# A change to a kernel

A Trainium2 kernel in raw Bass. Each change is traced through the code before it is run; then its result is given, and at the end why.

## The inputs

The reference program's inputs, by name, type and shape:

~~~text
x: float32 [8, 1024, 256]
adj: float32 [8, 1024, 1024]
L0_gnn_W: float32 [256, 512]
L1_gnn_Wv: float32 [256, 256]
L1_gnn_bv: float32 [256]
L1_gnn_aw: float32 [512, 1]
L1_gnn_ab: float32 [1]
L1_gnn_Wk: float32 [3, 256, 256]
L1_gnn_bk: float32 [3, 256]
L2_gnn_W1: float32 [256, 256]
L2_gnn_b1: float32 [256]
L2_gnn_W2: float32 [256, 256]
L2_gnn_b2: float32 [256]
L2_gnn_W3: float32 [256, 256]
L2_gnn_b3: float32 [256]
L3_gnn_Wq: float32 [256, 256]
L3_gnn_bq: float32 [256]
L3_gnn_Wk: float32 [256, 256]
L3_gnn_bk: float32 [256]
L3_gnn_Wv: float32 [256, 256]
L3_gnn_bv: float32 [256]
L3_gnn_Wo: float32 [256, 256]
L3_gnn_bo: float32 [256]
~~~

## The kernel

This version passes the check below. Parts that the changes do not touch are left out, as marked.

~~~python
from contextlib import ExitStack
import concourse.bass as bass
from concourse import mybir
F32 = mybir.dt.float32
F32R = mybir.dt.float32r
ALU = mybir.AluOpType
ACT = mybir.ActivationFunctionType
AX = mybir.AxisListType
P = 128
def build_program(nc: bass.Bass, d: dict, out: bass.AP):
    B, N, F = d["x"].shape
    NT = N // P
    FT = F // P
    HALVES = N // 512
    TPH = NT // HALVES
    H = 8
    HD = F // H
    G = P // HD
    UNITS = NT * H
    EPS_DEG, EPS_ROW, EPS_LN = 1e-6, 1e-12, 1e-5
    SLOPE = 0.2
    LAG = 2
    QSCALE = 2.0 * HD ** -0.5
    STACK = 3 * HD
    COPIES = 2 * G * HALVES
    W_L0X, W_L0G, W_K0, W_K1, W_K2, W_G1, W_G2, W_G3, W_Q, W_K, W_V, W_O = range(12)
    BLOCKS = NT // 2
    PAIRS = NT // 2
    x_units = lambda layer, half: [("x", layer, half, ft) for ft in range(FT)]
    halves_of = lambda name, t: [(name, t, half) for half in range(HALVES)]
    adj_units = lambda *js: sum([halves_of("adj", j) for j in js], [])
    TP_L0 = adj_units(0, 1) + x_units(0, 0) + adj_units(2, 3) + x_units(0, 1) + adj_units(4, 5, 6, 7)
    TP_L1 = x_units(1, 0) + x_units(1, 1) + [("al", t) for t in range(NT)]
    TP_ORDER = TP_L0 + TP_L1 + sum([x_units(layer, half) for layer in (2, 3) for half in range(HALVES)], [])
    tp = {unit: n for n, unit in enumerate(TP_ORDER)}
    TP_UNITS = len(TP_ORDER)
    def banks_of(n, unit):
        if n < len(TP_L0):
            return ((4, 5, 2, 3)[n % 4],)
        if unit[0] == "al":
            return ((6, 7), (4, 5))[unit[1] % 2]
        return (4 + n % 2,)
    BANKS = [banks_of(n, unit) for n, unit in enumerate(TP_ORDER)]
    FREED = [max([m + 1 for m in range(n) if set(BANKS[m]) & set(BANKS[n])], default=0) for n in range(TP_UNITS)]
    QK = [(1, 0, 0), (1, 1, 0), (0, 0, 0), (1, 0, 1), (1, 1, 1), (0, 1, 0), (0, 0, 1), (0, 1, 1)]
    PR_ORDER = ([("g", k) for k in range(PAIRS)] + [("layer 0", t) for t in range(NT)] +
                [("sj", 0), ("si", 0), ("v", 0), ("v", 1), ("sj", 1)] + [("v", k) for k in range(2, PAIRS)] + [("si", 1)] +
                [("z", k) for k in range(PAIRS)] + [("h", t) for t in range(NT)] +
                [(f"conv {c}", k) for c in range(3) for k in range(PAIRS)] +
                [("qk", part) for part in QK] + [("values", k) for k in range(PAIRS)])
    pr = {unit: n for n, unit in enumerate(PR_ORDER)}
    PR_UNITS = len(PR_ORDER)
    x_d = d["x"].rearrange("b (t p) f -> b p t f", p=P)
    adj_d = d["adj"].rearrange("b (t p) m -> b t p m", p=P)
    out_d = out.rearrange("b (t p) f -> b t p f", p=P)
    x3_d = nc.dram_tensor("x3_spill", [NT, P, F], F32, kind="Internal").ap()
    t_d = nc.dram_tensor("t_spill", [2, NT, P, N], F32, kind="Internal").ap()
    with ExitStack() as ctx:
        def sb(name, shape, dt=F32, stack=ctx):
            return stack.enter_context(nc.sbuf_tensor(name, shape, dt))
        def sem(name):
            return ctx.enter_context(nc.semaphore(name))
# ... lines 63 to 79 left out
        xn = sb("xn", [P, NT, F])
# ... lines 81 to 112 left out
        ctx.enter_context(nc.sbuf_tensor("t_area", [P, 2 * NT * N], F32))
# ... lines 114 to 127 left out
        ctx.enter_context(nc.sbuf_tensor("u_area", [P, 4 * NT * F], F32))
# ... lines 129 to 137 left out
            qk0_hi = sb("qk0_hi", [P, 2, N], F32R, s)
# ... lines 139 to 141 left out
        ctx.enter_context(nc.sbuf_tensor("r_area", [P, 4 * N], F32))
        ps = ctx.enter_context(nc.psum_tensor("ps", [P, 8, 512], F32))
        ACC, TP, PR = 0, 4, 6
# ... lines 145 to 148 left out
        def p_half(u, half):
            if half == 0:
                return pt_0[:, u % P0SLOTS, :, :]
            k = (u + P1SLOTS - 2) % P1SLOTS
            return pt_1[:, k, :, :] if k < P1SLOTS - 2 else pt_2[:, k - (P1SLOTS - 2), :, :]
# ... lines 154 to 171 left out
        pr_full = sem("pr_full")
        pr_act = sem("pr_act")
        pr_free = sem("pr_free")
# ... lines 175 to 191 left out
        var_ready = sem("var_ready")
        rstd_ready = sem("rstd_ready")
        neg_mean = sem("neg_mean")
        xr_biased = sem("xr_biased")
        shift_ready = sem("shift_ready")
        ln_done = sem("ln_done")
        spilled = sem("spilled")
        qk_hi = sem("qk_hi")
        stacked = [sem(f"stacked{g}") for g in range(G)]
        copies_full = sem("copies_full")
        copies_act = sem("copies_act")
        copies_dve = sem("copies_dve")
        s_full = sem("s_full")
# ... lines 205 to 221 left out
        def tp_bank(n):
            return ps[:, BANKS[n][0], :]
        def nth(b, per, n):
            return b * per + n
        def qk_place(part, staged, kept):
            ft, m, half = part
            return (staged[:, m * N + half * 512:m * N + (half + 1) * 512] if ft == 1 else
                    kept[:, m, half * 512:(half + 1) * 512])
        def copies_place(n):
            h, m, half = n // 4, n // 2 % 2, n % 2
            return (q_stack, k_stack)[m][0:STACK, h, half * 512:(half + 1) * 512]
        def tp_x(layer, half):
            return tp["x", layer, half, 0]
        def tp_a(layer, j):
            return tp["adj", j, 0]
        def al_pair(t):
            first = BANKS[tp["al", t]][0]
            return ps[:, first:first + 2, :].rearrange("p h (j i) -> p (h j) i", i=P)
        AF_L0, AF_P2, AF_C1, AF_C2, AF_C3, AF_PER = 0, NT, 2 * NT, 2 * NT + 4, 2 * NT + 8, 3 * NT + 8
        U_G, U_V, U_Z, U_C, U_PER = 0, 4, 4 + PAIRS, 4 + 2 * PAIRS, 4 + 5 * PAIRS
        LN_PER = 4 * NT
        block = ctx.enter_context(nc.Block())
        @block.sync
        def _(sp):
# ... lines 246 to 264 left out
            for h in range(2):
                sp.dma_start(xn[:, TPH * h:TPH * (h + 1), :], x_d[0, :, TPH * h:TPH * (h + 1), :]).then_inc(x_in[h], 16)
            for t in range(NT):
                sp.dma_start(adjn[:, t, :], adj_d[0, t]).then_inc(adj_in[t], 16)
            def element(b, last):
# ... lines 270 to 275 left out
                    at = slice(2 * k * P, 2 * (k + 1) * P)
                    sp.wait_ge(acc_full, nth(b, AF_PER, AF_P2 + 2 * k + 2))
                    for n, kept in enumerate((t_hi, t_lo)):
                        sp.dma_start(f32(kept[:, :, at]), t_d[n, :, :, at].rearrange("j p n -> p j n")).then_inc(t_in[k], 16)
                for t in range(NT):
                    sp.wait_ge(ln_done, nth(b, LN_PER, 2 * NT + t + 1))
                    sp.dma_start(x3_d[t], xn[:, t, :]).then_inc(spilled, 16)
                for g in range(G):
                    rows = slice(HD * g, HD * (g + 1))
                    for n in range(2):
                        if g == 0:
                            sp.wait_ge(pr_free, nth(b, PR_UNITS, pr["qk", (1, n, 1)] + 1))
                        at = slice(n * N, (n + 1) * N)
                        hi, lo = f32(u_hi[rows, at]), f32(u_lo[rows, at])
                        stack = q_stack if n == 0 else k_stack
                        for part, src in enumerate((hi, hi, lo) if n == 0 else (lo, hi, hi)):
                            sp.dma_start(f32(stack[HD * part:HD * (part + 1), G + g, :]), src).then_inc(stacked[g], 16)
                for g in range(G):
                    sp.wait_ge(stacked[g], nth(b, 16 * 6, 16 * 6))
                for t in range(NT):
                    if t == 0:
                        sp.wait_ge(spilled, nth(b, 16 * NT, 16 * NT))
                    if t >= 2:
                        store(b, t - 2)
                        sp.wait_ge(out_done[t % 2], nth(b, 8 * NT, 16 * (t // 2)))
                    sp.dma_start(xr[:, t % 2, :], x3_d[t]).then_inc(xr_in[t % 2], 16)
                    if not last:
                        sp.wait_ge(masked, nth(b, UNITS, H * (t + 1)))
                        sp.dma_start(adjn[:, t, :], adj_d[b + 1, t]).then_inc(adj_in[t], 16)
                if not last:
                    sp.wait_ge(ctx_done, nth(b, 2 * NT, 2 * NT))
                    for h in range(2):
                        sp.dma_start(xn[:, TPH * h:TPH * (h + 1), :],
                                     x_d[b + 1, :, TPH * h:TPH * (h + 1), :]).then_inc(x_in[h], 16)
                store(b, NT - 2)
                store(b, NT - 1)
# ... lines 312 to 314 left out
            def store(b, t):
                sp.wait_ge(ln_done, nth(b, LN_PER, 3 * NT + t + 1))
                sp.dma_start(out_d[b, t], xr[:, t % 2, :]).then_inc(out_done[t % 2], 16)
# ... lines 318 to 320 left out
        SET_LOADS = 16 * (1 + 1 + 3 + 5 + 2 + 2 + 4 + 4)
# ... lines 322 to 331 left out
            def layer_norm(b, layer):
                for t in range(NT):
                    norm_tile(b, layer, t)
            def norm_tile(b, layer, t):
                k = t % 4
                pool.wait_ge(stat_ready, nth(b, LN_PER, layer * NT + t + 1))
                pool.tensor_tensor(vare[:, k:k + 1], mv[:, k, 1:2], eps_ln[:, :], ALU.add).then_inc(var_ready, 1)
                pool.tensor_tensor(nmean[:, k:k + 1], zero[:, :], mv[:, k, 0:1], ALU.subtract).then_inc(neg_mean, 1)
                pool.wait_ge(var_ready, nth(b, LN_PER, layer * NT + t + 1))
                pool.tensor_tensor(rstd[:, k:k + 1], vare[:, k:k + 1], expo[:, 0:1], ALU.pow).then_inc(rstd_ready, 1)
                pool.wait_ge(neg_mean, nth(b, LN_PER, layer * NT + t + 1))
                pool.wait_ge(rstd_ready, nth(b, LN_PER, layer * NT + t + 1))
                pool.tensor_tensor(shift[:, k:k + 1], nmean[:, k:k + 1], rstd[:, k:k + 1],
                                   ALU.mult).then_inc(shift_ready, 1)
# ... lines 346 to 367 left out
        def _(pe):
            def three(dst, a_hi, a_lo, b_hi, b_lo, first, last, check=False):
                pe.matmul(dst, a_hi, b_hi, start=first, stop=False, skip_group_check=check)
                pe.matmul(dst, a_hi, b_lo, start=False, stop=False, skip_group_check=check)
                return pe.matmul(dst, a_lo, b_hi, start=False, stop=last, skip_group_check=check)
# ... lines 373 to 403 left out
            def tp_wait(b, n):
                if FREED[n]:
                    pe.wait_ge(tp_free, nth(b, TP_UNITS, FREED[n]))
            def transpose_x_half(b, layer, half):
                n = tp_x(layer, half)
                if layer == 0:
                    pe.wait_ge(x_in[half], nth(b, 16, 16))
                else:
                    pe.wait_ge(ln_done, nth(b, LN_PER, (layer - 1) * NT + TPH * (half + 1)))
                for ft in range(FT):
                    tp_wait(b, n)
                    for t in range(TPH):
                        last = pe.transpose(tp_bank(n)[:, t * P:(t + 1) * P],
                                            xn[:, TPH * half + t, ft * P:(ft + 1) * P], ident)
                    last.then_inc(tp_full, 1)
                    n += 1
            def transpose_adj(b, layer, j):
                for half in range(HALVES):
                    n = tp_a(layer, j) + half
                    tp_wait(b, n)
                    for t in range(TPH):
                        i = TPH * half + t
                        if layer == 0 and j == 0:
                            pe.wait_ge(adj_in[i], nth(b, 16, 16))
                        last = pe.transpose(tp_bank(n)[:, t * P:(t + 1) * P],
                                            adjn[:, i, j * P:(j + 1) * P], ident)
                    last.then_inc(tp_full, 1)
            def transpose_alpha(b, t):
                pe.wait_ge(al_ready, nth(b, NT, t + 1))
                if t == 0:
                    pe.wait_ge(pr_free, nth(b, PR_UNITS, pr["si", 1] + 1))
                tp_wait(b, tp["al", t])
                for j in range(NT):
                    last = pe.transpose(al_pair(t)[:, j, :], al(t)[:, j * P:(j + 1) * P], ident)
                last.then_inc(tp_full, 1)
            def project(dst, w, rows, a_hi=xt_hi, a_lo=xt_lo):
                for ft in range(FT):
                    last = three(dst, a_hi[:, ft, rows * P:(rows + 1) * P], a_lo[:, ft, rows * P:(rows + 1) * P],
                                 w_hi[:, w, ft, :], w_lo[:, w, ft, :], ft == 0, ft == FT - 1)
                return last
            def pr_bank(b, n):
                if n >= 2 and PR_ORDER[n - 2][0] == "z":
                    pe.wait_ge(pr_act, nth(b, NT + PAIRS, NT + PR_ORDER[n - 2][1] + 1))
                elif n >= 2 and PR_ORDER[n - 2][0] == "layer 0":
                    pe.wait_ge(pr_act, nth(b, NT + PAIRS, PR_ORDER[n - 2][1] + 1))
                elif n >= 2:
                    pe.wait_ge(pr_free, nth(b, PR_UNITS, n - 1))
                return ps[:, PR + n % 2, :]
            def project_pairs(b, name, w, rows_ready, pairs=range(PAIRS)):
                for k in pairs:
                    pe.wait_ge(*rows_ready(k))
                    dst = pr_bank(b, pr[name, k])
                    for s in range(2):
                        last = project(dst[:, s * F:(s + 1) * F], w, 2 * k + s)
                    last.then_inc(pr_full, 1)
            def rows_wait(b, name, j):
                if j % 2 == 0:
                    if name == "z":
                        pe.wait_ge(u_ready, nth(b, PAIRS, j // 2 + 1))
                    else:
                        pe.wait_ge(pr_free, nth(b, PR_UNITS, pr[name, j // 2] + 1))
            def transposed_product(dst, ft, j, half, first, last):
                return three(dst, uh[:, j, ft * P:(ft + 1) * P], ul[:, j, ft * P:(ft + 1) * P],
                             t_hi[:, j, half * 512:(half + 1) * 512], t_lo[:, j, half * 512:(half + 1) * 512],
                             first, last)
            def repeated(w, ft):
                return w[:, ft, 0:1].broadcast_to([P, P])
            def si_columns(b, half):
                dst = pr_bank(b, pr["si", half])
                for t in range(TPH):
                    rows = slice((TPH * half + t) * P, (TPH * half + t + 1) * P)
                    for ft in range(FT):
                        for part in (xt_hi, xt_lo):
                            last = pe.matmul(dst[:, 2 * t:2 * t + 2], part[:, ft, rows], wsi_pair[:, ft, :],
                                             start=(ft == 0 and part is xt_hi), stop=(ft == FT - 1 and part is xt_lo))
                last.then_inc(pr_full, 1)
            def xt_wait(b, layer):
                return lambda k: (tp_free, nth(b, TP_UNITS, tp_x(layer, k // (PAIRS // 2)) + 2))
            def row_product(b, t, af):
                name, k = {AF_L0: ("g", 0), AF_P2: ("z", NT), AF_C3: ("conv 2", 2 * NT)}[af]
                if t >= 4:
                    pe.wait_ge(acc_free, nth(b, 3 * NT, k + t - 3))
                for j in range(NT):
                    if t == 0:
                        rows_wait(b, name, j)
                    if t == 0 and af == AF_L0:
                        pe.wait_ge(tp_free, nth(b, TP_UNITS, tp_a(0, j) + 2))
                    last = three(ps[:, ACC + t % 4, 0:F], t_hi[:, j, t * P:(t + 1) * P], t_lo[:, j, t * P:(t + 1) * P],
                                 uh[:, j, :], ul[:, j, :], j == 0, j == NT - 1)
                last.then_inc(acc_full, 1)
            def stack_copies(b, n):
                h, m, half = n // 4, n // 2 % 2, n % 2
                if n >= 4:
                    pe.wait_ge(copies_dve if n % 2 else copies_act, nth(b, COPIES // 2, n // 2 - 1))
                at = slice(half * 512, (half + 1) * 512)
                block = lambda k, count: placer[:, (4 * h + k) * HD:(4 * h + k + count) * HD]
                dst = ps[0:STACK, ACC + n % 4, :]
                if m == 0:
                    pe.matmul(dst, block(2, 3), qk0_hi[:, 0, at], start=True, stop=False)
                    last = pe.matmul(dst, block(0, 3), qk0_lo[:, 0, at], start=False, stop=True)
                else:
                    pe.matmul(dst, block(1, 3), qk0_hi[:, 1, at], start=True, stop=False)
                    last = pe.matmul(dst, block(3, 3), qk0_lo[:, 1, at], start=False, stop=True)
                last.then_inc(copies_full, 1)
            def scores(b, u):
                qt, h = divmod(u, H)
                if u == 0:
                    pe.wait_ge(copies_act, nth(b, COPIES // 2, COPIES // 2))
                    pe.wait_ge(copies_dve, nth(b, COPIES // 2, COPIES // 2))
                if G <= u < 2 * G:
                    pe.wait_ge(stacked[u - G], nth(b, 16 * 6, 16 * 6))
                if u >= 2:
                    pe.wait_ge(masked, nth(b, UNITS, u - 1))
                for half in range(HALVES):
                    last = pe.matmul(ps[:, 2 * (u % 2) + half, :], q_stack[0:STACK, h, qt * P:(qt + 1) * P],
                                     k_stack[0:STACK, h, half * 512:(half + 1) * 512], start=True, stop=True)
                last.then_inc(s_full, 1)
            def transpose_p(b, u):
                pe.wait_ge(exp_done, nth(b, UNITS, u + 1))
                for half in range(HALVES):
                    if u >= 1:
                        pe.wait_ge(p_dve if half == 0 else p_act, nth(b, UNITS, u))
                    for t in range(TPH):
                        last = pe.transpose(ps[:, TP + half, t * P:(t + 1) * P],
                                            r[:, u % RSLOTS, (TPH * half + t) * P:(TPH * half + t + 1) * P], ident)
                    last.then_inc(p_full, 1)
            def context(b, grp, part):
                qt, g = divmod(grp, 2)
                if part == 0:
                    pe.wait_ge(p_dve, nth(b, UNITS, G * grp + G))
                    if grp == 0:
                        pe.wait_ge(pr_free, nth(b, PR_UNITS, PR_UNITS))
                    elif g == 0:
                        pe.wait_ge(c_raw, nth(b, NT, qt))
# ... lines 538 to 546 left out
            def spread_denominators(b, qt):
                pe.wait_ge(rp_ready, nth(b, NT, qt + 1))
                if qt >= 1:
                    pe.wait_ge(h_sum, nth(b, NT, qt))
                for g in range(2):
                    for hh in range(G):
                        h = g * G + hh
                        last = pe.matmul(ps[HD * hh:HD * (hh + 1), 7, g * P:(g + 1) * P],
                                         rprow[:, qt % 2, h:h + 1].broadcast_to([P, HD]), ident[:, :],
                                         start=True, stop=True, tile_position=(0, HD * hh))
                last.then_inc(rbc_full, 1)
            def output(b, qt):
                pe.wait_ge(c_ready, nth(b, NT, qt + 1))
                for g in range(2):
                    last = three(ps[:, 7, 0:F], c_hi[:, g, :], c_lo[:, g, :], w_hi[:, W_O, g, :], w_lo[:, W_O, g, :],
                                 g == 0, g == 1)
                last.then_inc(o_full, 1)
            pe.wait_ge(set_act, 12)
            for b in range(B):
# ... lines 566 to 617 left out
                for t in range(NT):
                    project(pr_bank(b, pr["h", t])[:, 0:F], W_K0, t).then_inc(pr_full, 1)
                    row_product(b, t, AF_P2)
                    if t == NT - 3:
                        transpose_x_half(b, 2, 0)
                project_pairs(b, "conv 0", W_G1, xt_wait(b, 2), range(2))
                transpose_x_half(b, 2, 1)
                project_pairs(b, "conv 0", W_G1, xt_wait(b, 2), range(2, PAIRS))
                pe.wait_ge(acc_free, nth(b, 3 * NT, 2 * NT))
                for half in range(HALVES):
                    for k in range(BLOCKS // 2 * half, BLOCKS // 2 * (half + 1)):
                        pe.wait_ge(t_in[k], nth(b, 32, 32))
                    for ft in range(FT):
# ... lines 631 to 634 left out
                        last.then_inc(acc_full, 1)
                h_wait = lambda c: (lambda k: (h_ready, nth(b, 8, 4 * c + (2 if k < NT // 4 else 4))))
                project_pairs(b, "conv 1", W_G2, h_wait(0))
                for half in range(HALVES):
                    for ft in range(FT):
# ... lines 640 to 643 left out
                        last.then_inc(acc_full, 1)
                project_pairs(b, "conv 2", W_G3, h_wait(1))
                for t in range(NT):
                    row_product(b, t, AF_C3)
                    if t == NT - 3:
                        transpose_x_half(b, 3, 0)
                for n, (ft, m, half) in enumerate(QK):
                    if n == 3:
                        transpose_x_half(b, 3, 1)
                    pe.wait_ge(tp_free, nth(b, TP_UNITS, tp_x(3, half) + 2))
                    dst = pr_bank(b, pr["qk", (ft, m, half)])
                    cols_h, w = slice(half * 512, (half + 1) * 512), (W_Q, W_K)[m]
                    for et in range(FT):
                        last = three(dst, w_hi[:, w, et, ft * P:(ft + 1) * P], w_lo[:, w, et, ft * P:(ft + 1) * P],
                                     xt_hi[:, et, cols_h], xt_lo[:, et, cols_h], et == 0, et == FT - 1)
                    last.then_inc(pr_full, 1)
                pe.wait_ge(pr_free, nth(b, PR_UNITS, pr["qk", QK[-1]] + 1))
                for n in range(COPIES):
                    stack_copies(b, n)
                scores(b, 0)
                for s in range(UNITS + 10):
                    if s + 1 < UNITS:
                        scores(b, s + 1)
                    if s < PAIRS:
                        project_pairs(b, "values", W_V, xt_wait(b, 3), range(s, s + 1))
                    if LAG <= s < UNITS + LAG:
                        transpose_p(b, s - LAG)
                    for part in range(2):
                        grp, late = divmod(s - 7 - 2 * part, G)
                        if late == 0 and 0 <= grp < 2 * NT:
                            context(b, grp, part)
                    if s >= 12 and (s - 12) % H == 0 and (s - 12) // H < NT:
# ... lines 676 to 679 left out
        def _(act):
# ... lines 681 to 683 left out
            for n, slot in enumerate((W_L0X, W_L0G, W_Q, W_K, W_V, W_O)):
                act.wait_ge(set_pe, n + 1)
                copy(w_hi[:, slot, :, :].rearrange("p k o -> p (k o)"), ps[:, TP + n % 2, :],
                     QSCALE if slot == W_Q else 1.0).then_inc(set_act, 1)
            copy(w_hi[:, W_K0:W_G3 + 1, :, :].rearrange("p w k o -> p (w k o)"),
                 st_nat[:, :, :, :].rearrange("p w k o -> p (w k o)")).then_inc(set_act, 1)
            copy(ones_2[:, :], ones[:, 0:2])
            for k in range(0, 4 * G * HD, P):
                copy(placer[:, k:k + P], ones[:, :], 0.0)
            copy(placer[:, 4 * G * HD:], ones[:, 0:2 * HD], 0.0).then_inc(set_act, 1)
            act.wait_ge(set_act, 8)
            for h in range(G):
# ... lines 696 to 712 left out
            def x_transposed(b, layer, half):
                for ft in range(FT):
                    n = tp_x(layer, half) + ft
                    act.wait_ge(tp_full, nth(b, TP_UNITS, n + 1))
                    copy(xt_hi[:, ft, half * 512:(half + 1) * 512], tp_bank(n)).then_inc(tp_hi, 1)
            def adj_transposed(b, layer, j):
                for half in range(HALVES):
                    n = tp_a(layer, j) + half
                    act.wait_ge(tp_full, nth(b, TP_UNITS, n + 1))
                    copy(t_hi[:, j, half * 512:(half + 1) * 512], tp_bank(n)).then_inc(tp_hi, 1)
            def rows_from_pr(b, name, pairs=range(PAIRS)):
                for k in pairs:
                    n = pr[name, k]
                    act.wait_ge(pr_full, nth(b, PR_UNITS, n + 1))
                    copy(u_hi[:, k * 512:(k + 1) * 512], ps[:, PR + n % 2, :]).then_inc(u_act, 1)
            def hidden(b, c, af):
                for k in range(2 * FT):
                    n, half, ft = 4 * c + k, k // FT, k % FT
                    act.wait_ge(acc_full, nth(b, AF_PER, af(k)))
                    if n >= 2:
                        act.wait_ge(h_ready, nth(b, 8, n - 1))
                    act.activation(ev[:, n % 2, 0:512], ps[:, ACC + k, :], ACT.Relu,
                                   bias=cols[:, c, ft:ft + 1]).then_inc(h_raw, 1)
                    act.wait_ge(h_raw, nth(b, 8, n + 1))
                    copy(xt_hi[:, ft, half * 512:(half + 1) * 512], ev[:, n % 2, 0:512]).then_inc(h_hi, 1)
            def normalise(b, layer, t):
                act.wait_ge(shift_ready, nth(b, LN_PER, layer * NT + t + 1))
                src, dst = (y[:, t % 4, :], xn[:, t, :]) if layer < 3 else (xr[:, t % 2, :], xr[:, t % 2, :])
                act.activation(dst, src, ACT.Identity, bias=shift[:, t % 4:t % 4 + 1],
                               scale=rstd[:, t % 4:t % 4 + 1]).then_inc(ln_done, 1)
            for b in range(B):
# ... lines 744 to 771 left out
                def scaled(t):
                    if t == TPH:
                        act.wait_ge(si_ready, nth(b, 2, 2))
                    act.activation(al(t), sj_row[:, :], ACT.Identity, bias=si_scaled[:, t:t + 1],
                                   scale=SLOPE).then_inc(e_scaled, 1)
                def exponential(t):
                    act.wait_ge(e_lin, nth(b, NT, t + 1))
                    act.activation(al(t), al(t), ACT.Exp).then_inc(e_exp, 1)
# ... lines 780 to 794 left out
                for k in range(NT // 2 + 1):
                    if k < NT // 2:
                        n = pr["z", k]
                        act.wait_ge(pr_full, nth(b, PR_UNITS, n + 1))
                        if k >= 2:
                            act.wait_ge(pr_free, nth(b, PR_UNITS, pr["z", k - 2] + 1))
                        copy(ev[:, k % 2, 0:512], ps[:, PR + n % 2, :]).then_inc(pr_act, 1)
                    if k >= 1:
                        act.wait_ge(pr_free, nth(b, PR_UNITS, pr["z", k - 1] + 1))
                        copy(u_hi[:, (k - 1) * 512:k * 512], ev[:, (k - 1) % 2, 512:1024]).then_inc(u_act, 1)
                for t in range(NT - 3):
                    normalise(b, 1, t)
# ... lines 807 to 817 left out
                rows_from_pr(b, "conv 2")
                for t in range(NT - 3):
                    normalise(b, 2, t)
                x_transposed(b, 3, 0)
                normalise(b, 2, NT - 3)
                normalise(b, 2, NT - 2)
                for k, part in enumerate(QK):
                    if k == 2:
                        normalise(b, 2, NT - 1)
                    if k == 3:
                        x_transposed(b, 3, 1)
                    ft, m, half = part
                    n = pr["qk", part]
                    act.wait_ge(pr_full, nth(b, PR_UNITS, n + 1))
                    act.activation(qk_place(part, u_hi, qk0_hi), ps[:, PR + n % 2, :], ACT.Identity,
                                   bias=cols[:, 2 + m, ft:ft + 1]).then_inc(qk_hi, 1)
                for n in range(0, COPIES, 2):
                    act.wait_ge(copies_full, nth(b, COPIES, n + 1))
                    copy(copies_place(n), ps[0:STACK, ACC + n % 4, :]).then_inc(copies_act, 1)
                for s in range(UNITS + 14):
                    if s >= 21 and (s - 21) % H == 0 and (s - 21) // H < NT:
                        normalise(b, 3, (s - 21) // H)
                    if LAG <= s < UNITS + LAG:
                        u = s - LAG
                        if u == 0:
# ... lines 843 to 845 left out
                        if u >= P1SLOTS:
                            act.wait_ge(ctx_done, nth(b, 2 * NT, (u - P1SLOTS) // G + 1))
                        copy(p_half(u, 1).rearrange("p t q -> p (t q)"), ps[:, TP + 1, :]).then_inc(p_act, 1)
                    if s < UNITS:
                        qt, h = divmod(s, H)
                        act.wait_ge(neg_max, nth(b, UNITS, s + 1))
                        if h == 0 and qt >= 2:
                            act.wait_ge(rp_ready, nth(b, NT, qt - 1))
                        act.activation(r[:, s % RSLOTS, :], r[:, s % RSLOTS, :], ACT.Exp, bias=nmax[:, s % 4:s % 4 + 1],
                                       accum_out=prow[:, qt % 2, h:h + 1]).then_inc(exp_done, 1)
                    if s >= 13 and (s - 13) % H == 0 and (s - 13) // H < NT:
                        qt = (s - 13) // H
                        act.wait_ge(rbc_full, nth(b, NT, qt + 1))
                        if qt >= 1:
                            act.wait_ge(c_raw, nth(b, NT, qt))
                        copy(rbc[:, :, :].rearrange("p g q -> p (g q)"), ps[:, 7, 0:2 * P]).then_inc(rbc_ready, 1)
                    if s >= 14 and (s - 14) % H == 0 and (s - 14) // H < NT:
                        qt = (s - 14) // H
                        act.wait_ge(c_raw, nth(b, NT, qt + 1))
                        if qt >= 1:
                            act.wait_ge(o_full, nth(b, NT, qt))
                        copy(c_hi[:, :, :], c_f[:, :, :]).then_inc(c_hi_ready, 1)
        @block.vector
        def _(dve):
# ... lines 870 to 877 left out
            dve.wait_ge(set_pe, 7)
            dve.tensor_copy(st_wvt[:, :, :].rearrange("p k o -> p (k o)"), ps[:, TP, :]).then_inc(set_dve, 1)
            dve.memset(st_ab[:, 1:2], 0.0).then_inc(set_dve, 1)
            dve.wait_ge(set_act, 7)
# ... lines 882 to 892 left out
            def alone():
                dve.sem_inc(passed, 1)
            def rest(dst, value, hi, done):
                dve.tensor_tensor(dst, value, f32(hi), ALU.subtract).then_inc(done, 1)
            def x_transposed(b, layer, half):
                for ft in range(FT):
                    n = tp_x(layer, half) + ft
                    at = slice(half * 512, (half + 1) * 512)
                    dve.wait_ge(tp_hi, nth(b, TP_UNITS, n + 1))
                    dve.tensor_tensor(xt_lo[:, ft, at], tp_bank(n), f32(xt_hi[:, ft, at]),
                                      ALU.subtract).then_inc(tp_free, 1)
            def adj_transposed(b, layer, j):
                for half in range(HALVES):
                    n = tp_a(layer, j) + half
                    at = slice(half * 512, (half + 1) * 512)
                    dve.wait_ge(tp_hi, nth(b, TP_UNITS, n + 1))
                    dve.tensor_tensor(t_lo[:, j, at], tp_bank(n), f32(t_hi[:, j, at]),
                                      ALU.subtract).then_inc(tp_free, 1)
            def rows_from_pr(b, name, u0, pairs=range(PAIRS)):
                for k in pairs:
                    n = pr[name, k]
                    at = slice(k * 512, (k + 1) * 512)
                    dve.wait_ge(u_act, nth(b, U_PER, u0 + k + 1))
                    dve.tensor_tensor(u_lo[:, at], ps[:, PR + n % 2, :], f32(u_hi[:, at]),
                                      ALU.subtract).then_inc(pr_free, 1)
            def tile_stats(b, layer, t):
                raw_stats(b, layer, t)
                mean_variance(b, layer, t)
            def raw_stats(b, layer, t):
                src = y[:, t % 4, :] if layer < 3 else xr[:, t % 2, :]
                if layer < 3:
                    dve.wait_ge(y_ready, nth(b, 3 * NT, layer * NT + t + 1))
                else:
                    dve.wait_ge(h_sum, nth(b, NT, t + 1))
                dve.bn_stats(stats[:, t % 4, :], src).then_inc(bn_raw, 1)
            def mean_variance(b, layer, t):
                dve.wait_ge(bn_raw, nth(b, LN_PER, layer * NT + t + 1))
                alone()
                dve.bn_aggr(mv[:, t % 4, :], stats[:, t % 4, :]).then_inc(stat_ready, 1)
            def y_free(b, layer, t):
                if t >= 4:
                    dve.wait_ge(ln_done, nth(b, LN_PER, layer * NT + t - 3))
            def relu_residual(b, layer, t):
                y_free(b, layer, t)
                dve.scalar_tensor_tensor(out=y[:, t % 4, :], in0=ev[:, t % 2, F:2 * F], scalar=0.0, in1=xn[:, t, :],
                                         op0=ALU.max, op1=ALU.add).then_inc(y_ready, 1)
            def si_half(b, half):
                n, rows = pr["si", half], slice(TPH * half, TPH * (half + 1))
                dve.wait_ge(pr_full, nth(b, PR_UNITS, n + 1))
                dve.tensor_reduce(si_col[:, rows], ps[:, PR + n % 2, 0:2 * TPH].rearrange("p (t k) -> p t k", k=2),
                                  AX.X, ALU.add).then_inc(pr_free, 1)
                dve.wait_ge(pr_free, nth(b, PR_UNITS, n + 1))
                dve.tensor_scalar(si_scaled[:, rows], si_col[:, rows], SLOPE, None, ALU.mult).then_inc(si_ready, 1)
            def hidden(b, c):
                for k in range(2 * FT):
                    n, half, ft = 4 * c + k, k // FT, k % FT
                    at = slice(half * 512, (half + 1) * 512)
                    dve.wait_ge(h_hi, nth(b, 8, n + 1))
                    rest(xt_lo[:, ft, at], ev[:, n % 2, 0:512], xt_hi[:, ft, at], h_ready)
            for b in range(B):
# ... lines 953 to 995 left out
                def linear(t):
                    dve.wait_ge(e_scaled, nth(b, NT, t + 1))
                    dve.scalar_tensor_tensor(out=al(t), in0=sj_row[:, :], scalar=si_col[:, t:t + 1], in1=al(t),
                                             op0=ALU.add, op1=ALU.max).then_inc(e_lin, 1)
                def weights(t):
                    dve.wait_ge(e_exp, nth(b, NT, t + 1))
                    alone()
                    dve.tensor_tensor_reduce(out=al(t), in0=al(t), in1=adjn[:, t, :], scale=1.0, scalar=0.0, op0=ALU.mult,
                                             op1=ALU.add, accum_out=rsum[:, t:t + 1]).then_inc(al_ready, 1)
# ... lines 1005 to 1041 left out
                for t in range(NT + 1):
                    if t < NT:
                        n = pr["h", t]
                        dve.wait_ge(pr_full, nth(b, PR_UNITS, n + 1))
                        dve.tensor_tensor(ev[:, t % 2, 0:F], ps[:, PR + n % 2, 0:F], bias_k[:, :],
                                          ALU.add).then_inc(pr_free, 1)
                        dve.wait_ge(pr_free, nth(b, PR_UNITS, n + 1))
                        dve.wait_ge(acc_full, nth(b, AF_PER, AF_P2 + t + 1))
                        dve.scalar_tensor_tensor(out=ev[:, t % 2, F:2 * F], in0=ps[:, ACC + t % 4, 0:F],
# ... lines 1051 to 1064 left out
                for t in range(NT + 1):
                    if t < NT:
# ... lines 1067 to 1069 left out
                        dve.wait_ge(acc_free, nth(b, 3 * NT, 2 * NT + t + 1))
                        y_free(b, 2, t)
                        dve.tensor_tensor(y[:, t % 4, :], ev[:, t % 2, 0:F], xn[:, t, :], ALU.add).then_inc(y_ready, 1)
                        tile_stats(b, 2, t)
                    if t == NT - 3:
                        x_transposed(b, 3, 0)
                for k, part in enumerate(QK):
                    if k == 3:
                        x_transposed(b, 3, 1)
                    ft, m, half = part
                    n = pr["qk", part]
                    dve.wait_ge(qk_hi, nth(b, 8, k + 1))
                    dve.scalar_tensor_tensor(out=qk_place(part, u_lo, qk0_lo), in0=ps[:, PR + n % 2, :],
                                             scalar=cols[:, 2 + m, ft:ft + 1], in1=f32(qk_place(part, u_hi, qk0_hi)),
                                             op0=ALU.add, op1=ALU.subtract).then_inc(pr_free, 1)
                for n in range(1, COPIES, 2):
                    dve.wait_ge(copies_full, nth(b, COPIES, n + 1))
                    dve.tensor_copy(copies_place(n), ps[0:STACK, ACC + n % 4, :]).then_inc(copies_dve, 1)
                for s in range(UNITS + 13):
                    if s < UNITS:
                        qt, h = divmod(s, H)
                        dve.wait_ge(s_full, nth(b, UNITS, s + 1))
                        if s >= RSLOTS:
                            dve.wait_ge(p_full, nth(b, 2 * UNITS, 2 * (s - RSLOTS) + 2))
                        if s >= 4:
                            dve.wait_ge(neg_max, nth(b, UNITS, s - 3))
                        alone()
                        dve.tensor_tensor_reduce(
                            out=r[:, s % RSLOTS, :], in0=ps[:, 2 * (s % 2):2 * (s % 2) + 2, :].rearrange("p a c -> p (a c)"),
                            in1=adjn[:, qt, :], scale=1.0, scalar=-3.0e38, op0=ALU.mult, op1=ALU.max,
                            accum_out=mmax[:, s % 4:s % 4 + 1]).then_inc(masked, 1)
                    if s < PAIRS:
                        n = pr["values", s]
                        if s == 0:
                            dve.wait_ge(spilled, nth(b, 16 * NT, 16 * NT))
                        dve.wait_ge(pr_full, nth(b, PR_UNITS, n + 1))
                        dve.tensor_copy(xn[:, 2 * s:2 * s + 2, :].rearrange("p t f -> p (t f)"),
                                        ps[:, PR + n % 2, :]).then_inc(pr_free, 1)
                    if LAG <= s < UNITS + LAG:
                        u = s - LAG
                        if u == 0:
                            for g in range(G):
                                dve.wait_ge(stacked[g], nth(b, 16 * 6, 16 * 6))
                        dve.wait_ge(p_full, nth(b, 2 * UNITS, 2 * u + 1))
                        if u >= P0SLOTS:
                            dve.wait_ge(ctx_half, nth(b, 2 * NT, (u - P0SLOTS) // G + 1))
                        dve.tensor_copy(p_half(u, 0).rearrange("p t q -> p (t q)"), ps[:, TP, :]).then_inc(p_dve, 1)
                    if s >= 8 and (s - 8) % H == 0 and (s - 8) // H < NT:
                        qt = (s - 8) // H
# ... lines 1119 to 1142 left out
def kernel(**inputs):
# ... lines 1144 to 1149 left out
    for name, value in inputs.items():
        a = np.ascontiguousarray(value)
        arrays[f"in_{name}"] = a
        drams[name] = nc.dram_tensor(f"in_{name}", a.shape, mybir.dt.from_np(a.dtype), kind="ExternalInput").ap()
    shape = arrays["in_x"].shape
    out = nc.dram_tensor("out", shape, F32, kind="ExternalOutput").ap()
# ... lines 1156 to 1159 left out
~~~

## The check

Each version is built for the chip and then run in the instruction-level simulator with its race detector on. The run must end, and the outputs must be finite and agree with the reference within bounds. A version can fail by a data race, a semaphore race, a deadlock, NaN or inf, wrong values, a read of memory that it has not written, or a refusal by the build. The simulator fills memory that was never written with NaN and refuses most reads of bytes that still belong to an earlier tile.

## Change 1, to the kernel above

~~~diff
--- before.py
+++ after.py
@@ -22,7 +22,7 @@
     LAG = 2
     QSCALE = 2.0 * HD ** -0.5
     STACK = 3 * HD
-    COPIES = 2 * G * HALVES
+    COPIES = [(h, m, half) for half in range(HALVES) for m in range(2) for h in range(G)]
     W_L0X, W_L0G, W_K0, W_K1, W_K2, W_G1, W_G2, W_G3, W_Q, W_K, W_V, W_O = range(12)
     BLOCKS = NT // 2
     PAIRS = NT // 2
@@ -42,12 +42,13 @@
         return (4 + n % 2,)
     BANKS = [banks_of(n, unit) for n, unit in enumerate(TP_ORDER)]
     FREED = [max([m + 1 for m in range(n) if set(BANKS[m]) & set(BANKS[n])], default=0) for n in range(TP_UNITS)]
-    QK = [(1, 0, 0), (1, 1, 0), (0, 0, 0), (1, 0, 1), (1, 1, 1), (0, 1, 0), (0, 0, 1), (0, 1, 1)]
+    QK = [(1, 0, 0), (1, 1, 0), (0, 0, 0), (0, 1, 0), (1, 0, 1), (1, 1, 1), (0, 0, 1), (0, 1, 1)]
     PR_ORDER = ([("g", k) for k in range(PAIRS)] + [("layer 0", t) for t in range(NT)] +
                 [("sj", 0), ("si", 0), ("v", 0), ("v", 1), ("sj", 1)] + [("v", k) for k in range(2, PAIRS)] + [("si", 1)] +
                 [("z", k) for k in range(PAIRS)] + [("h", t) for t in range(NT)] +
                 [(f"conv {c}", k) for c in range(3) for k in range(PAIRS)] +
-                [("qk", part) for part in QK] + [("values", k) for k in range(PAIRS)])
+                [("qk", part) for part in QK[:4]] + [("values", 0)] + [("qk", part) for part in QK[4:]] +
+                [("values", k) for k in range(1, PAIRS)])
     pr = {unit: n for n, unit in enumerate(PR_ORDER)}
     PR_UNITS = len(PR_ORDER)
     x_d = d["x"].rearrange("b (t p) f -> b p t f", p=P)
@@ -195,7 +196,7 @@
         xr_biased = sem("xr_biased")
         shift_ready = sem("shift_ready")
         ln_done = sem("ln_done")
-        spilled = sem("spilled")
+        spilled = [sem(f"spilled{h}") for h in range(2)]
         qk_hi = sem("qk_hi")
         stacked = [sem(f"stacked{g}") for g in range(G)]
         copies_full = sem("copies_full")
@@ -228,8 +229,10 @@
             return (staged[:, m * N + half * 512:m * N + (half + 1) * 512] if ft == 1 else
                     kept[:, m, half * 512:(half + 1) * 512])
         def copies_place(n):
-            h, m, half = n // 4, n // 2 % 2, n % 2
+            h, m, half = COPIES[n]
             return (q_stack, k_stack)[m][0:STACK, h, half * 512:(half + 1) * 512]
+        def copies_bank(n):
+            return ps[0:STACK, ACC + n % 4 if n < 3 * G else TP + n % 2, :]
         def tp_x(layer, half):
             return tp["x", layer, half, 0]
         def tp_a(layer, j):
@@ -279,7 +282,7 @@
                         sp.dma_start(f32(kept[:, :, at]), t_d[n, :, :, at].rearrange("j p n -> p j n")).then_inc(t_in[k], 16)
                 for t in range(NT):
                     sp.wait_ge(ln_done, nth(b, LN_PER, 2 * NT + t + 1))
-                    sp.dma_start(x3_d[t], xn[:, t, :]).then_inc(spilled, 16)
+                    sp.dma_start(x3_d[t], xn[:, t, :]).then_inc(spilled[t // TPH], 16)
                 for g in range(G):
                     rows = slice(HD * g, HD * (g + 1))
                     for n in range(2):
@@ -294,7 +297,8 @@
                     sp.wait_ge(stacked[g], nth(b, 16 * 6, 16 * 6))
                 for t in range(NT):
                     if t == 0:
-                        sp.wait_ge(spilled, nth(b, 16 * NT, 16 * NT))
+                        for half in spilled:
+                            sp.wait_ge(half, nth(b, 16 * TPH, 16 * TPH))
                     if t >= 2:
                         store(b, t - 2)
                         sp.wait_ge(out_done[t % 2], nth(b, 8 * NT, 16 * (t // 2)))
@@ -491,13 +495,16 @@
                     last = three(ps[:, ACC + t % 4, 0:F], t_hi[:, j, t * P:(t + 1) * P], t_lo[:, j, t * P:(t + 1) * P],
                                  uh[:, j, :], ul[:, j, :], j == 0, j == NT - 1)
                 last.then_inc(acc_full, 1)
+            def copied(b, n):
+                pe.wait_ge(copies_dve if n % 2 else copies_act, nth(b, 2 * G, n // 2 + 1))
             def stack_copies(b, n):
-                h, m, half = n // 4, n // 2 % 2, n % 2
-                if n >= 4:
-                    pe.wait_ge(copies_dve if n % 2 else copies_act, nth(b, COPIES // 2, n // 2 - 1))
+                h, m, half = COPIES[n]
+                pe.wait_ge(pr_free, nth(b, PR_UNITS, pr["qk", (0, m, half)] + 1))
+                if 4 <= n < 3 * G or n >= 3 * G + 2:
+                    copied(b, n - (4 if n < 3 * G else 2))
                 at = slice(half * 512, (half + 1) * 512)
                 block = lambda k, count: placer[:, (4 * h + k) * HD:(4 * h + k + count) * HD]
-                dst = ps[0:STACK, ACC + n % 4, :]
+                dst = copies_bank(n)
                 if m == 0:
                     pe.matmul(dst, block(2, 3), qk0_hi[:, 0, at], start=True, stop=False)
                     last = pe.matmul(dst, block(0, 3), qk0_lo[:, 0, at], start=False, stop=True)
@@ -508,8 +515,10 @@
             def scores(b, u):
                 qt, h = divmod(u, H)
                 if u == 0:
-                    pe.wait_ge(copies_act, nth(b, COPIES // 2, COPIES // 2))
-                    pe.wait_ge(copies_dve, nth(b, COPIES // 2, COPIES // 2))
+                    copied(b, 3 * G - 2)
+                    copied(b, 3 * G - 1)
+                if u < G:
+                    copied(b, 3 * G + u)
                 if G <= u < 2 * G:
                     pe.wait_ge(stacked[u - G], nth(b, 16 * 6, 16 * 6))
                 if u >= 2:
@@ -648,8 +657,12 @@
                     if t == NT - 3:
                         transpose_x_half(b, 3, 0)
                 for n, (ft, m, half) in enumerate(QK):
-                    if n == 3:
+                    if n == 4:
                         transpose_x_half(b, 3, 1)
+                        project_pairs(b, "values", W_V, xt_wait(b, 3), range(1))
+                    if n == 7:
+                        for k in range(G):
+                            stack_copies(b, k)
                     pe.wait_ge(tp_free, nth(b, TP_UNITS, tp_x(3, half) + 2))
                     dst = pr_bank(b, pr["qk", (ft, m, half)])
                     cols_h, w = slice(half * 512, (half + 1) * 512), (W_Q, W_K)[m]
@@ -657,14 +670,16 @@
                         last = three(dst, w_hi[:, w, et, ft * P:(ft + 1) * P], w_lo[:, w, et, ft * P:(ft + 1) * P],
                                      xt_hi[:, et, cols_h], xt_lo[:, et, cols_h], et == 0, et == FT - 1)
                     last.then_inc(pr_full, 1)
-                pe.wait_ge(pr_free, nth(b, PR_UNITS, pr["qk", QK[-1]] + 1))
-                for n in range(COPIES):
+                for n in range(G, 3 * G + 2):
                     stack_copies(b, n)
                 scores(b, 0)
                 for s in range(UNITS + 10):
                     if s + 1 < UNITS:
                         scores(b, s + 1)
-                    if s < PAIRS:
+                    if s == 0:
+                        for n in range(3 * G + 2, 4 * G):
+                            stack_copies(b, n)
+                    if 1 <= s < PAIRS:
                         project_pairs(b, "values", W_V, xt_wait(b, 3), range(s, s + 1))
                     if LAG <= s < UNITS + LAG:
                         transpose_p(b, s - LAG)
@@ -821,19 +836,23 @@
                 x_transposed(b, 3, 0)
                 normalise(b, 2, NT - 3)
                 normalise(b, 2, NT - 2)
+                def stacks_copied(ns):
+                    for n in ns:
+                        act.wait_ge(copies_full, nth(b, len(COPIES), n + 1))
+                        copy(copies_place(n), copies_bank(n)).then_inc(copies_act, 1)
                 for k, part in enumerate(QK):
                     if k == 2:
                         normalise(b, 2, NT - 1)
-                    if k == 3:
+                    if k == 4:
                         x_transposed(b, 3, 1)
+                    if k == 7:
+                        stacks_copied(range(0, G, 2))
                     ft, m, half = part
                     n = pr["qk", part]
                     act.wait_ge(pr_full, nth(b, PR_UNITS, n + 1))
                     act.activation(qk_place(part, u_hi, qk0_hi), ps[:, PR + n % 2, :], ACT.Identity,
                                    bias=cols[:, 2 + m, ft:ft + 1]).then_inc(qk_hi, 1)
-                for n in range(0, COPIES, 2):
-                    act.wait_ge(copies_full, nth(b, COPIES, n + 1))
-                    copy(copies_place(n), ps[0:STACK, ACC + n % 4, :]).then_inc(copies_act, 1)
+                stacks_copied(range(G, 4 * G, 2))
                 for s in range(UNITS + 14):
                     if s >= 21 and (s - 21) % H == 0 and (s - 21) // H < NT:
                         normalise(b, 3, (s - 21) // H)
@@ -1073,18 +1092,30 @@
                         tile_stats(b, 2, t)
                     if t == NT - 3:
                         x_transposed(b, 3, 0)
+                def stacks_copied(ns):
+                    for n in ns:
+                        dve.wait_ge(copies_full, nth(b, len(COPIES), n + 1))
+                        dve.tensor_copy(copies_place(n), copies_bank(n)).then_inc(copies_dve, 1)
+                def values(k):
+                    n = pr["values", k]
+                    if k % 2 == 0:
+                        dve.wait_ge(spilled[k // 2], nth(b, 16 * TPH, 16 * TPH))
+                    dve.wait_ge(pr_full, nth(b, PR_UNITS, n + 1))
+                    dve.tensor_copy(xn[:, 2 * k:2 * k + 2, :].rearrange("p t f -> p (t f)"),
+                                    ps[:, PR + n % 2, :]).then_inc(pr_free, 1)
                 for k, part in enumerate(QK):
-                    if k == 3:
+                    if k == 4:
                         x_transposed(b, 3, 1)
+                        values(0)
+                    if k == 7:
+                        stacks_copied(range(1, G, 2))
                     ft, m, half = part
                     n = pr["qk", part]
                     dve.wait_ge(qk_hi, nth(b, 8, k + 1))
                     dve.scalar_tensor_tensor(out=qk_place(part, u_lo, qk0_lo), in0=ps[:, PR + n % 2, :],
                                              scalar=cols[:, 2 + m, ft:ft + 1], in1=f32(qk_place(part, u_hi, qk0_hi)),
                                              op0=ALU.add, op1=ALU.subtract).then_inc(pr_free, 1)
-                for n in range(1, COPIES, 2):
-                    dve.wait_ge(copies_full, nth(b, COPIES, n + 1))
-                    dve.tensor_copy(copies_place(n), ps[0:STACK, ACC + n % 4, :]).then_inc(copies_dve, 1)
+                stacks_copied(range(G + 1, 3 * G + 2, 2))
                 for s in range(UNITS + 13):
                     if s < UNITS:
                         qt, h = divmod(s, H)
@@ -1098,13 +1129,10 @@
                             out=r[:, s % RSLOTS, :], in0=ps[:, 2 * (s % 2):2 * (s % 2) + 2, :].rearrange("p a c -> p (a c)"),
                             in1=adjn[:, qt, :], scale=1.0, scalar=-3.0e38, op0=ALU.mult, op1=ALU.max,
                             accum_out=mmax[:, s % 4:s % 4 + 1]).then_inc(masked, 1)
-                    if s < PAIRS:
-                        n = pr["values", s]
-                        if s == 0:
-                            dve.wait_ge(spilled, nth(b, 16 * NT, 16 * NT))
-                        dve.wait_ge(pr_full, nth(b, PR_UNITS, n + 1))
-                        dve.tensor_copy(xn[:, 2 * s:2 * s + 2, :].rearrange("p t f -> p (t f)"),
-                                        ps[:, PR + n % 2, :]).then_inc(pr_free, 1)
+                    if s == 0:
+                        stacks_copied(range(3 * G + 3, 4 * G, 2))
+                    if 1 <= s < PAIRS:
+                        values(s)
                     if LAG <= s < UNITS + LAG:
                         u = s - LAG
                         if u == 0:
~~~

### Trace

1. The hunks, in order (H=8 is printed; 512-column halves and F-wide pairs in a 512 bank fit N=1024, F=256, so NT=8, FT=2, HD=32, G=4, TPH=4, PAIRS=4, STACK=96).
 - `COPIES` becomes a list of 16 triples ordered half, m, h.
 - `QK` is reordered so all half-0 parts come first; `PR_ORDER` puts ("values",0) after four qk units.
 - `spilled` becomes two semaphores.
 - `copies_place` reads the list; the new `copies_bank` gives banks 0-3 for n<12 and 4/5 for n≥12.
 - SP: spill increments and waits are split.
 - PE: `copied`, `stack_copies` and `scores` get new waits; values 0 and copies 0-3 move into the QK loop; copies 14, 15 move behind scores(1).
 - ACT and DVE: `stacks_copied` is called in pieces, and DVE gets `values(k)`.

2. Counts. The old `COPIES` was 2·4·2 = 16; the list also has 16. n=0-3 is (h,m0,half0), 4-7 is m1 half0, 8-11 is m0 half1, 12-15 is m1 half1. ACT runs 0,2 then 4..14: 8 increments. DVE runs 1,3, then `range(G + 1, 3 * G + 2, 2)` = 5,7,9,11,13, then 15: 8. `nth(b, 2 * G, n // 2 + 1)` therefore names exactly copy n on its parity's engine. PE emits 0-3, 4-13, 14-15, so `copies_full` n+1 matches.

3. PR numbering. The units before qk are 4+8+8+4+8+12 = 44. QK[0..3] are 44-47, values 0 is 48, QK[4..7] are 49-52, values 1-3 are 53-55, total 56. PE issues QK 0-3, values 0, QK 4-7, then values at s=1..3. DVE increments `pr_free` in the same order, with `values(0)` at k==4. Both sides compute the bank from `pr[...] % 2`: unit 48 uses bank 6 after `pr_free` ≥ 47, i.e. unit 46 evacuated. Consistent.

4. Does values 0 read xt too early? `xt_wait(b, 3)` for k=0 asks `tp_x(3,0)+2`, and rows 0-1 lie in half 0. QK[3]=(0,1,0) also needs only half 0. QK[4] needs half 1, transposed at n==4 on PE, k==4 on ACT and on DVE. Its `ln_done` wait of 24 needs normalise(2,7), which ACT issues at k==2, before the QK[2] evacuation. No cycle.

5. Does `values(0)` overwrite xn tiles 0-1 while they are read? The readers are the layer-3 transposes, the spill DMAs and the DVE residual. The transposes precede values 0 on PE, and the Trainium skill's TensorE page says matmuls complete in program order, so `pr_full` covers them. The residual feeds statistics that lead to `ln_done`, which the spill waits for. `dve.wait_ge(spilled[k // 2], nth(b, 16 * TPH, ...))` needs 64, the total of four DMAs on that semaphore, so no partial count can satisfy it. k=2 waits for `spilled[1]` before tiles 4-5, and k=3 follows it. SP waits for both before reading `x3_d`. Closed.

6. Banks 0-3 at copies 0-3. Before them the layer-2 row products used these banks. Copy 0 waits `pr_free` ≥ 47. DVE reaches that increment only after its layer-2 loop, whose `dve.wait_ge(acc_free, nth(b, 3 * NT, 2 * NT + t + 1))` runs to t=7. So all accumulators are released. Copies 4-11 wait for `copied(n - 4)`, the same bank's previous evacuation.

7. Are the qk0 sources ready? n=0-3 want unit 46 → 47; 4-7 unit 47 → 48; 8-11 unit 51 → 52; 12-15 unit 52 → 53. DVE's `pr_free` follows ACT's `qk_hi`, so both hi and lo parts are written.

8. Banks 4/5 at copies 12, 13. There is no `copied` wait. Their last user is the layer-3 half-1 transpose; PE already waited `tp_free` ≥ `tp_x(3,1)+2` at QK[4], which DVE posts after ACT's read. Copies 14, 15 wait for 12, 13. Next user: `transpose_p(0)` at s=2 writes bank 4, then 5. PE passed scores(2) (s=1), waiting copied(14), and scores(3) (s=2), waiting copied(15), both ahead of `transpose_p`. Closed by `if u < G: copied(b, 3 * G + u)`.

9. Scores. scores(0) writes banks 0, 1 and scores(1) banks 2, 3. `copied(10)` and `copied(11)` give six on each engine, covering every copy through 11. Data for h=0: q from n=0 and 8, k from n=4 and 12; copied(12) closes the last. h=1,2,3 add 13, 14, 15. Later query tiles use q half 1, n=8-11, already covered. Heads 4-7 keep the `stacked` waits, and SP's gates, units 49 and 50, follow 44 and 45 too.

10. Deadlock in the new interleaving? At k==7 ACT and DVE wait for copies 0-3, which PE issues before QK[7] and which need only unit 46. PE then issues QK[7] on `pr_free` ≥ 51, DVE's k==6. Later: scores(0) needs ACT copy 12; PE issued it earlier. scores(1) needs DVE copy 13, which precedes DVE's s=0 work. Copies 14 and 15 need 12 and 13. ACT waits for 14 before its first exponential; PE reaches 14 without needing that exponential, and scores(2) comes after. DVE takes masked(0) on scores(0), then waits for copy 15. No cycle.

11. Does an early score write destroy qk0? The area allocations are partly left out. The size of `r_area`, 4·N, equals `qk0_hi` plus `qk0_lo`, so r slots may share those bytes. masked(0) writes r slot 0; if it shares the first N columns, that is m=0, whose last copies (8-11) precede scores(0) on PE. Copies 14, 15 read m=1. masked(1) writes slot 1 only after DVE's `stacks_copied(range(3 * G + 3, 4 * G, 2))` waited `copies_full` for 16, hence after both matmuls. Closed on that layout.

12. Does the earlier writing of the stacks hit shared bytes? If they share the t area, the last t readers are the row products, ahead of the copy matmuls on PE, and evacuation waits for `copies_full`. SP's head 4-7 writes were already that early. QK[7] now runs beside the evacuation of copies 0-3, and its inputs xt are still read by later values units.

13. Legality: the moved copies read PSUM from ACT and DVE only, 96 partitions and 512 columns, one bank each. One semaphore is added; no new SBUF. Helpers are called inside their own batch iteration.

14. Weighing: nothing found fails. The riskiest new access is copies 14, 15 reading qk0 and using banks 4/5 beside the first scores; DVE's `copies_full` wait before masked(1) and the `copied(b, 3 * G + u)` waits before `transpose_p(0)` close it. The remaining doubt is the unprinted buffer layout. The forecast is a pass.

Verdict before the run: it passes the check (chance of passing: 87 in 100).

### Result

The version passed the check. It also gave the right result on a Trainium2 chip.

## Why change 1 passed

A near version read memory that it had not written, or went out of bounds:

~~~text
RuntimeError: Attempt to read data for sbuf tensor qk0_hi (id: 71) accessed memory that's potentially conflicting with
  - r (line 63, 
~~~

From that version to this one (the hunks that bear on the fault; 7 others are left out):

~~~diff
--- before.py
+++ after.py
@@ -23,7 +23,5 @@
     QSCALE = 2.0 * HD ** -0.5
     STACK = 3 * HD
-    COPIES = [(h, 0, 0) for h in range(G)] + [(h, 1, 0) for h in range(G)] + [(h, 1, 1) for h in range(G)] + \
-             [(h, 0, 1) for h in range(G)]
-    EARLY = 3 * G
+    COPIES = [(h, m, half) for half in range(HALVES) for m in range(2) for h in range(G)]
     W_L0X, W_L0G, W_K0, W_K1, W_K2, W_G1, W_G2, W_G3, W_Q, W_K, W_V, W_O = range(12)
     BLOCKS = NT // 2
@@ -682,5 +671,5 @@
                                      xt_hi[:, et, cols_h], xt_lo[:, et, cols_h], et == 0, et == FT - 1)
                     last.then_inc(pr_full, 1)
-                for n in range(G, 2 * G + 2):
+                for n in range(G, 3 * G + 2):
                     stack_copies(b, n)
                 scores(b, 0)
@@ -689,10 +678,8 @@
                         scores(b, s + 1)
                     if s == 0:
-                        for n in range(2 * G + 2, EARLY):
+                        for n in range(3 * G + 2, 4 * G):
                             stack_copies(b, n)
                     if 1 <= s < PAIRS:
                         project_pairs(b, "values", W_V, xt_wait(b, 3), range(s, s + 1))
-                    if PAIRS <= s < PAIRS + G:
-                        stack_copies(b, EARLY + s - PAIRS)
                     if LAG <= s < UNITS + LAG:
                         transpose_p(b, s - LAG)
@@ -1146,5 +1131,5 @@
                             accum_out=mmax[:, s % 4:s % 4 + 1]).then_inc(masked, 1)
                     if s == 0:
-                        stacks_copied(range(2 * G + 3, EARLY, 2))
+                        stacks_copied(range(3 * G + 3, 4 * G, 2))
                     if 1 <= s < PAIRS:
                         values(s)
~~~

The weakest place is `qk0_hi`, read by late stack copies while the first masked scores are written into `r`. The message shows that the two conflict. `r_area` has 4·N columns, as many as `qk0_hi` and a like-sized `qk0_lo` together; the exact slot layout is left out, so the match of slot to row is likely.

Here `COPIES = [(h, m, half) for half in range(HALVES) ...` makes n=8-11 the last m=0 copies. `for n in range(G, 3 * G + 2):` issues 4-13 before `scores(b, 0)`. Matmuls complete in program order (the Trainium skill's TensorE page), so masked(0), which waits for `s_full`, follows every m=0 read. Copies 14 and 15 read m=1. DVE runs `stacks_copied(range(3 * G + 3, 4 * G, 2))`, waiting for `copies_full` 16, before masked(1).

The near version put m=0, half 1 at n=12-15 and issued them by `stack_copies(b, EARLY + s - PAIRS)` at s=4-7. At s=4 PE has just issued scores(5), which waits for `masked` 4. So `r` had been written four times before that read of `qk0_hi`, matching the message. No wait there could help: the order itself was too late. The rule, that shared bytes must be last read before their next writer, comes from the code and the message.

The trace in hindsight. The forecast was right. Step 11 decided it: m=0 reads end before scores(0), and the `copies_full` 16 wait precedes masked(1). It inferred the overlap from `r_area`'s size; the near message confirms that `r` and `qk0_hi` conflict, though the slot-to-row layout stays unprinted.

Step 10 is false in one place: "QK[7] on `pr_free` ≥ 51, DVE's k==6". QK[7] is unit 52, and 51 increments cover units 0-50. Unit 50 is QK[5], so the increment is DVE's k==5. DVE's k==5 precedes its copies 1 and 3, so the no-cycle conclusion stands.

The other counts recompute: 8 copies per engine, 44 units before qk, 56 in all, 64 per `spilled` semaphore. Step 12 rested on left-out area layouts; the pass settles that doubt for this version.

To carry over. When staged copies are moved behind the first consumer steps, list which rows of the staging buffer each late copy reads and check that the first writer of any buffer sharing those bytes waits for that read. Reordering the copy list can decide this as much as the waits do.
